# A change to a kernel

A Trainium2 kernel in raw Bass. Each change is traced through the code before it is run; then its result is given, and at the end why.

## The inputs

From the reference program:

~~~python
kernel_name = 'mk_decoder_preln_d1_seqx_r4_4fdc66'
~~~

The reference program's inputs, by name, type and shape:

~~~text
x: float32 [16, 256, 256]
ctx_1024: float32 [16, 77, 256]
L0_attn_W: float32 [256, 768]
L0_xattn_Wq: float32 [256, 256]
L0_xattn_bq: float32 [256]
L0_xattn_Wk: float32 [256, 256]
L0_xattn_bk: float32 [256]
L0_xattn_Wv: float32 [256, 256]
L0_xattn_bv: float32 [256]
L0_ffn_Wfc_s: float32 [256, 1024]
L0_ffn_bfc_s: float32 [1024]
L0_ffn_Wproj_s: float32 [1024, 256]
L0_ffn_bproj_s: float32 [256]
L0_ffn_Wr: float32 [256, 8]
L0_ffn_Wfc: float32 [8, 256, 1024]
L0_ffn_bfc: float32 [8, 1024]
L0_ffn_Wproj: float32 [8, 1024, 256]
L0_ffn_bproj: float32 [8, 256]
~~~

## The kernel

This version passes the check below. Parts that the changes do not touch are left out, as marked.

~~~python
from contextlib import ExitStack
import concourse.bass as bass
from concourse import mybir
F32 = mybir.dt.float32
F16 = mybir.dt.float16
I32 = mybir.dt.int32
U32 = mybir.dt.uint32
ALU = mybir.AluOpType
ACT = mybir.ActivationFunctionType
AX = mybir.AxisListType
ds = bass.ds
P = 128
LN_EPS = 1e-5
ATTN_EPS = 1e-6
W_SCALE = 256.0
A_SCALE = 16.0
UNSCALE = 1.0 / (W_SCALE * A_SCALE)
LAG = 4
SLOTS = 4
LAST = 4
CONVERT_FROM = 3
def decoder_layer(nc, x, ctx_in, attn_w, wq_in, bq_in, wk_in, bk_in, wv_in, bv_in,
                  fc_s, bfc_s, proj_s, bproj_s, wr_in, fc, bfc, proj, bproj, out):
    B, S, D = x.shape
    CK = ctx_in.shape[1]
    E, _, H = fc.shape
    T = B * S
    TB = S // P
    TILES = T // P
    DK = D // P
    FC = H // P
    BLK = S
    NSH = T // BLK
    NRT = 2 * T // BLK + E - 1
    NBLK = NSH + NRT
    ROW = D + E + 1
    HALVES = 2 * (E + 1)
    SCALE = float(D) ** -0.5
    CONVERT_END = 8
    LOOPS = (NRT - 4) // SLOTS
    assert CONVERT_FROM + LAST < CONVERT_END < NSH - 2 and CONVERT_END % 2 == 0
    PADS = 3
    PAD_STEPS = NRT // PADS
    assert NRT % 4 == 3 and NRT % PADS == 0 and PAD_STEPS == B - 3
    assert S == 256 and D == 256 and H == 1024 and CK <= P
    rows_dram = nc.dram_tensor("rows_by_expert", [NRT * BLK, ROW], F32).ap()
    x2_dram = nc.dram_tensor("x2_residual", [T, D], F32).ap()
    def tiles_of(ap, b):
        return ap.rearrange("(b t p) n -> b p t n", t=TB, p=P)[ds(b, 1)].rearrange("b p t n -> p (b t) n")
    out_rows = out.rearrange("b s d -> (b s) d")
    x_rows = x.rearrange("b s d -> (b s) d")
    with ExitStack() as stack:
        def sb(name, shape, dt):
            return stack.enter_context(nc.sbuf_tensor(name, shape, dt))
        def pb(name, shape, dt=F32):
            return stack.enter_context(nc.psum_tensor(name, shape, dt))
        def sem(name):
            return stack.enter_context(nc.semaphore(name))
# ... lines 59 to 65 left out
        ident = sb("ident", [P, P], F32)
        ident16 = sb("ident16", [P, P], F16)
        earlier = sb("earlier", [P, P], F16)
# ... lines 69 to 71 left out
        bq = bias_cols[:, NB1:NB1 + DK]
        bk = bias_cols[:, NB1 + DK:NB1 + 2 * DK]
# ... lines 74 to 92 left out
        FW = ROW * TB + 512 + 1024 + 512 + 1024 + 1024 + 256
        fbuf = sb("expert_buffers", [P, FW], F32)
        at = [0]
        def cut(n):
            at[0] += n
            return fbuf[:, at[0] - n:at[0]]
# ... lines 99 to 110 left out
        regions = [[tail1, 0, 4096], [tail2, 0, 4096], [fbuf, 0, FW]]
        def lend(n, pattern=None, **dims):
            for r in regions:
                if r[2] - r[1] >= n:
                    r[1] += n
                    ap = r[0][:, r[1] - n:r[1]]
                    return ap.rearrange(pattern, **dims) if pattern else ap
            raise ValueError("no room")
        proj16 = lend(DK * 4 * D).bitcast(F16).rearrange("p (k l n) -> p k l n", k=DK, l=2)
        wk = lend(DK * D, "p (k n) -> p k n", k=DK)
        wv = lend(DK * D, "p (k n) -> p k n", k=DK)
        xn = [lend(TB * D, "p (t n) -> p t n", t=TB) for _ in range(3)]
        xnT = [lend(DK * S).bitcast(F16).rearrange("p (k l n) -> p k l n", k=DK, l=2) for _ in range(2)]
        xnT.append(lend(DK * S, "p (k n) -> p k n", k=DK))
        expk = lend(TB * D, "p (t n) -> p t n", t=TB)
        expq = lend(DK * S, "p (k n) -> p k n", k=DK)
        kfeat = lend(TB * D, "p (t n) -> p t n", t=TB)
        qfeatT = lend(DK * S, "p (k n) -> p k n", k=DK)
        q2T = lend(DK * S, "p (k n) -> p k n", k=DK)
        vones = lend(TB * (D + 1), "p (t n) -> p t n", t=TB)
        state = lend(DK * (D + 1), "p (k n) -> p k n", k=DK)
        ctx_sb = lend(D)
        ctxT = lend(DK * CK, "p (k n) -> p k n", k=DK)
        k2T = lend(DK * CK, "p (k n) -> p k n", k=DK)
        v2 = lend(D)
        bv = lend(D)
        prob = lend(TB * CK, "p (t n) -> p t n", t=TB)
        probT = lend(S)
        wr = lend(DK * E, "p (k n) -> p k n", k=DK)
        pad_row = lend(ROW)
        bias_rows = lend(P)
        flat_stage = [stage1[:, :], stage2[:, :, :].rearrange("p c n -> p (c n)")]
        route = [[tail2, 0, 4096]]
        def scratch(n):
            route[0][1] += n
            return tail2[:, route[0][1] - n:route[0][1]]
        TE = TILES * E
        def te(ap):
            return ap.rearrange("p (t e) -> p t e", e=E)
        hot = [te(scratch(TE)) for _ in range(2)]
        gated = te(scratch(TE))
        picked = scratch(TE).bitcast(F16)[:, 0:TE]
        iota_te = te(scratch(TE))
        iota_i = scratch(TE).bitcast(I32)
# ... lines 155 to 176 left out
        bank0 = pb("bank0", [P, 512])
        bank_kv = pb("bank_kv", [P, 2, 512])
        bank3 = pb("bank3", [P, 512])
        bank_st = pb("bank_st", [P, 2, 512])
        bank6 = pb("bank6", [P, 512])
        bank7 = pb("bank7", [P, 512])
        tr = bank0[:, :].rearrange("p (k n) -> p k n", k=DK)
        qps = bank3[:, :].rearrange("p (k n) -> p k n", k=DK)
        q2ps = bank6[:, :].rearrange("p (k n) -> p k n", k=DK)
        ctxT_ps = bank7[:, 0:DK * CK].rearrange("p (k n) -> p k n", k=DK)
        k2T_ps = bank7[:, 256:256 + DK * CK].rearrange("p (k n) -> p k n", k=DK)
        v2_ps = bank7[:, 0:D]
        sc_ps = bank7[:, 0:TB * CK].rearrange("p (t n) -> p t n", t=TB)
        pT_ps = bank7[:, 0:S]
        pv_ps = bank_kv[:, 0, :].rearrange("p (t n) -> p t n", t=TB)
        lg_ps = bank_kv[:, 1, 0:TB * E].rearrange("p (t n) -> p t n", t=TB)
        count_ps = bank6[:, :].rearrange("p (j n) -> p j n", j=2)
        hid = [bank0, bank3]
        ypair = [bank_kv, bank_st]
        rowT_ps = bank7[:, :].bitcast(F16)
        s = {}
        for name in ("proj_loaded proj_hi proj_lo const_loaded x_loaded ctx_loaded w1_loaded w2_loaded x2_stored pads_stored "
                     "ident16_set ones_set ident_set pow_set biasT_done bias_ready "
                     "sums_step stats_step var_ready rstd_ready xn1_ready xn2_ready xn3_ready "
                     "t1_done t2_done t3_done t1_copied t2_copied t1_split t2_split t3_copied "
                     "kv_done q_done expk_ready v_copied expq_ready reluk_ready reluq_ready kfeat_ready qfeat_ready "
                     "state_done state_copied attn_done z_step x1_ready "
                     "ctxT_done ctxT_copied k2v2_done k2_ready v2_ready q2_done q2_ready "
                     "scores_done smax_step smax_ready p_ready rinv_ready pT_done pT_copied pv_done x2_ready "
                     "logits_done logits_copied max_step top_step top_ready hi_step xf_ready w1_hi w2_hi w1_lo w2_lo "
                     "route_step route_iota exp_gate counts_done picked_ready routed rows_sent "
                     "up_done gelu_done g_hi g_ready down_done y_read y_ready rowT_done xT_ready "
                     "meta_taken carried xrow_loaded x2blk_loaded b2_loaded y_stored0 y_stored1 y_added").split():
            s[name] = sem(name)
        block = stack.enter_context(nc.Block())
        def live(b):
            return not isinstance(b, int) or 0 <= b < B
        def got(eng, name, b):
            eng.wait_ge(s[name], b + 1)
        def got_if(eng, name, b):
            if isinstance(b, int):
                b = min(b, B - 1)
                if b < 0:
                    return
            eng.wait_ge(s[name], b + 1)
        def apart(eng):
            eng.wait_ge(s["ones_set"], 1)
        def steps(eng, step, first, end):
            for i in range(-2, first):
                step(i)
            with eng.Fori(first, end) as i:
                step(i)
            for i in range(end, B + LAG + 1):
                step(i)
        def half_of(i):
            if isinstance(i, int) and not LAG <= i < B:
                return 2 * E + i if i in (0, 1) else None
            return i - LAG
        def part_count(i):
            if isinstance(i, int) and not LAG <= i < B:
                return min(max(i, 0), 2)
            return i - (LAG - 2)
# ... lines 239 to 255 left out
        def is_last(G):
            return isinstance(G, int) and G == NBLK - 1
        def next_kind(G, routed):
            if is_last(G):
                return None
            return "routed" if routed or (isinstance(G, int) and G == NSH - 1) else "shared"
        w1_half = fc.rearrange("e (k p) f -> (e k) p f", p=P)
        w2_half = proj.rearrange("e (h c p) n -> (e h) p c n", p=P, c=4)
        @block.sync
        def _(sp):
            def load(dst, src):
                sp.dma_start(dst, src).then_inc(s["const_loaded"], 16)
            sp.dma_start(rows[:, 0:TB, 0:D], tiles_of(x_rows, 0)).then_inc(s["x_loaded"], 16)
            for k in range(DK):
                rows_k = slice(k * P, (k + 1) * P)
                sp.dma_start(flat_stage[k][:, 0:3 * D], attn_w[rows_k, :]).then_inc(s["proj_loaded"], 16)
                sp.dma_start(flat_stage[k][:, 3 * D:4 * D], wq_in[rows_k, :]).then_inc(s["proj_loaded"], 16)
            load(wk, wk_in.rearrange("(k p) n -> p k n", p=P))
            load(wv, wv_in.rearrange("(k p) n -> p k n", p=P))
            load(wr, wr_in.rearrange("(k p) n -> p k n", p=P))
            load(bias_rows[0:E * FC, :], bfc.rearrange("e (c p) -> (e c) p", p=P))
            load(bias_rows[E * FC:NB1, :], bfc_s.rearrange("(c p) -> c p", p=P))
            load(bias_rows[NB1:NB1 + DK, :], bq_in.rearrange("(k p) -> k p", p=P))
            load(bias_rows[NB1 + DK:NB1 + 2 * DK, :], bk_in.rearrange("(k p) -> k p", p=P))
            load(bv, bv_in.rearrange("(a n) -> a n", a=1).broadcast_to([P, D]))
            w1_shared = fc_s.rearrange("(k p) f -> k p f", p=P)
            w2_shared = proj_s.rearrange("(h c p) n -> h p c n", p=P, c=4)
            def load_half(half, before):
                shared = isinstance(half, int) and half >= 2 * E
                a = w1_shared[half - 2 * E] if shared else w1_half[ds(half, 1)].rearrange("a p f -> p (a f)")
                c = w2_shared[half - 2 * E] if shared else w2_half[ds(half, 1)].rearrange("a p c n -> p (a c) n")
                sp.wait_ge(s["w1_lo"], before)
                sp.dma_start(stage1[:, :], a).then_inc(s["w1_loaded"], 16)
                sp.wait_ge(s["w2_lo"], before)
                sp.dma_start(stage2[:, :, :], c).then_inc(s["w2_loaded"], 16)
            def step(i):
                if isinstance(i, int) and i == 0:
                    sp.wait_ge(s["proj_lo"], 1)
                if (half := half_of(i)) is not None:
                    load_half(half, part_count(i))
                if not isinstance(i, int) or 1 <= i <= PAD_STEPS:
                    n = i - 1
                    sp.dma_start(rows_dram.rearrange("(n q p) w -> n p q w", p=P, q=PADS * TB)[ds(n, 1)]
                                 .rearrange("n p q w -> p (n q) w"),
                                 pad_row.rearrange("p (q w) -> p q w", q=1).broadcast_to([P, PADS * TB, ROW]))\
                        .then_inc(s["pads_stored"], 16)
                b = i + 3
                if (isinstance(b, int) and 1 <= b < B) or not isinstance(b, int):
                    sp.wait_ge(s["x_loaded"], b * 16)
                    sp.dma_start(rows[:, ds(b * TB, TB), 0:D], tiles_of(x_rows, b)).then_inc(s["x_loaded"], 16)
                if live(i - 1):
                    b = i - 1
                    sp.wait_ge(s["ctxT_done"], b)
                    sp.dma_start(ctx_sb[0:CK, :], ctx_in[ds(b, 1)].rearrange("b s d -> s (b d)"))\
                        .then_inc(s["ctx_loaded"], 16)
                if live(i - 3):
                    b = i - 3
                    got(sp, "x2_ready", b)
                    sp.wait_ge(s["x2_stored"], b * 16)
                    sp.dma_start(tiles_of(x2_dram, b), rows[:, ds(b * TB, TB), 0:D])\
                        .then_inc(s["x2_stored"], 16)
# ... lines 317 to 320 left out
            def load_b2(G, e):
                sp.wait_ge(s["y_read"], G)
                src = bproj_s.rearrange("(a n) -> a n", a=1) if isinstance(e, int) else bproj[ds(e, 1)]
                sp.dma_start(b2blk, src.broadcast_to([P, D])).then_inc(s["b2_loaded"], 16)
            def finish_shared(G, parity):
                got(sp, "y_ready", G)
                sp.dma_start(tiles_of(out_rows, G), ybuf[parity]).then_inc(s[f"y_stored{parity}"], 16)
            def shared_block(G, parity):
                if isinstance(G, int) and G == 0:
                    sp.wait_ge(s["x2_stored"], B * 16)
                else:
                    sp.wait_ge(s["y_ready"], G)
                sp.dma_start(x2blk, tiles_of(x2_dram, G)).then_inc(s["x2blk_loaded"], 16)
                load_b2(G, E)
                if not (isinstance(G, int) and G == 0):
                    finish_shared(G - 1, 1 - parity)
# ... lines 337 to 346 left out
            def load_rows(n):
                sp.wait_ge(s["meta_taken"], n)
                sp.dma_start(xrow, tiles_of(rows_dram, n)).then_inc(s["xrow_loaded"], 16)
            def expert_of(n):
                return sp.value_load(blk_expert[0:1, ds(n, 1)], min_val=0, max_val=E - 1)
# ... lines 352 to 361 left out
        def _(pool):
            pool.memset(minus_half[:, :], -0.5)
            pool.memset(pad_row, 0.0).then_inc(s["pow_set"], 1)
            pool.memset(ident[:, :], 0.0).then_inc(s["pow_set"], 1)
            pool.memset(earlier[:, :], 1.0).then_inc(s["pow_set"], 1)
            pool.wait_ge(s["pow_set"], 2)
# ... lines 368 to 373 left out
            pool.wait_ge(s["ident_set"], 1)
            pool.tensor_copy(ident16[:, :], ident[:, :]).then_inc(s["ident16_set"], 1)
            def convert_lo(half, before):
                pool.wait_ge(s["w1_hi"], before + 1)
                pool.tensor_tensor(w1[:, ds(half * 2048 + 1024, 1024)], stage1[:, :], w1[:, ds(half * 2048, 1024)],
                                   ALU.subtract).then_inc(s["w1_lo"], 1)
            def step(i):
                if (half := half_of(i)) is not None:
                    convert_lo(half, part_count(i))
                if not isinstance(i, int) or i < B + LAG - 1:
                    pool.wait_ge(s["var_ready"], i + 3)
                    pool.tensor_tensor(rstd[:, :], var_eps[:, :], minus_half[:, :], ALU.pow)\
                        .then_inc(s["rstd_ready"], 1)
# ... lines 387 to 406 left out
            def add_block(n, slot):
# ... lines 408 to 416 left out
                for t in range(TB):
                    pool.indirect_dma_start(
                        out=out_rows, out_offset=bass.IndirectOffsetOnAxis(ap=token[slot][:, t:t + 1].bitcast(U32), axis=0),
                        in_=ybuf[slot % 2][:, t, :], in_offset=None, bounds_check=last_token, oob_is_err=False,
                        compute_op=ALU.add).then_inc(s["y_added"], 16)
            add_block(0, 0)
            with pool.Fori(0, (NRT - 3) // SLOTS) as j:
# ... lines 424 to 429 left out
        def _(act):
            def copy(dst, src, name):
                act.activation(dst, src, ACT.Copy).then_inc(s[name], 1)
            def convert_w1(half, before):
                act.wait_ge(s["w1_loaded"], (before + 1) * 16)
                act.activation(w1[:, ds(half * 2048, 1024)], stage1[:, :], ACT.Copy, scale=W_SCALE)
                act.activation(stage1[:, :], stage1[:, :], ACT.Copy, scale=W_SCALE).then_inc(s["w1_hi"], 1)
            def convert_w2(half, before):
                act.wait_ge(s["w2_loaded"], (before + 1) * 16)
                act.activation(w2[:, ds(half * 2048, 1024)], flat_stage[1], ACT.Copy, scale=W_SCALE)\
                    .then_inc(s["w2_hi"], 1)
            def step(i):
                if live(i):
                    got(act, "t1_done", i)
                    act.activation(xnT[0][:, :, 0, :], tr, ACT.Copy, scale=A_SCALE).then_inc(s["t1_copied"], 1)
                if live(i - 1):
                    got(act, "state_done", i - 1)
                    copy(state, bank_st[:, :, 0:D + 1], "state_copied")
                if (half := half_of(i)) is not None:
                    convert_w1(half, part_count(i))
                if live(i - 3):
                    b = i - 3
                    got(act, "smax_ready", b)
                    got_if(act, "pT_done", b - 1)
                    for t in range(TB):
                        op = act.activation(prob[:, t, :], sc_ps[:, t, :], ACT.Exp, bias=nbias[:, t:t + 1],
                                            scale=SCALE, accum_out=psum_p[:, t:t + 1])
                    op.then_inc(s["p_ready"], 1)
                if (half := half_of(i)) is not None:
                    convert_w2(half, part_count(i))
                if live(i):
                    got(act, "kv_done", i)
                    got_if(act, "kfeat_ready", i - 1)
                    act.activation(expk, bank_kv[:, :, 0:D], ACT.Exp, scale=UNSCALE).then_inc(s["expk_ready"], 1)
                    got_if(act, "state_done", i - 1)
                    act.activation(kfeat, bank_kv[:, :, 0:D], ACT.Relu, scale=UNSCALE).then_inc(s["reluk_ready"], 1)
                    act.activation(vones[:, :, 0:D], bank_kv[:, :, D:2 * D], ACT.Copy, scale=UNSCALE)\
                        .then_inc(s["v_copied"], 1)
                    got(act, "q_done", i)
                    got_if(act, "qfeat_ready", i - 1)
                    act.activation(expq, qps, ACT.Exp, scale=UNSCALE).then_inc(s["expq_ready"], 1)
                if live(i - 3):
                    got(act, "pT_done", i - 3)
                    got_if(act, "pv_done", i - 4)
                    copy(probT[0:CK, :], pT_ps[0:CK, :], "pT_copied")
                if live(i - 2):
                    got(act, "t2_done", i - 2)
                    act.activation(xnT[1][:, :, 0, :], tr, ACT.Copy, scale=A_SCALE).then_inc(s["t2_copied"], 1)
                if live(i):
                    got_if(act, "attn_done", i - 1)
                    act.activation(qfeatT, qps, ACT.Relu, scale=UNSCALE).then_inc(s["reluq_ready"], 1)
                if live(i - 2):
                    got(act, "ctxT_done", i - 2)
                    copy(ctxT, ctxT_ps, "ctxT_copied")
                if isinstance(i, int) and i == B + LAG - 1:
                    got(act, "rowT_done", 0)
                    copy(xT[0].rearrange("p k l n -> p (k l n)"), rowT_ps, "xT_ready")
                if live(i - 4):
                    got(act, "t3_done", i - 4)
                    copy(xnT[2], tr, "t3_copied")
                if isinstance(i, int) and i == 0:
                    act.wait_ge(s["biasT_done"], 1)
                    copy(bias_cols[:, :], bank6[:, 0:NB1 + 2 * DK], "bias_ready")
                    act.wait_ge(s["bias_ready"], 1)
                if live(i - 2):
                    got(act, "k2v2_done", i - 2)
                    for m in range(DK):
                        op = act.activation(k2T[:, m, :], k2T_ps[:, m, :], ACT.Identity, bias=bk[:, m:m + 1])
                    op.then_inc(s["k2_ready"], 1)
                    got(act, "q2_done", i - 2)
                    for m in range(DK):
                        op = act.activation(q2T[:, m, :], q2ps[:, m, :], ACT.Identity, bias=bq[:, m:m + 1],
                                            scale=UNSCALE)
                    op.then_inc(s["q2_ready"], 1)
            act.wait_ge(s["proj_loaded"], 2 * DK * 16)
            for k in range(DK):
                op = act.activation(proj16[:, k, 0, :], flat_stage[k], ACT.Copy, scale=W_SCALE)
            op.then_inc(s["proj_hi"], 1)
            steps(act, step, LAG + 1, B)
            act.wait_ge(s["route_step"], 1)
            act.activation(edlog, dlog, ACT.Exp).then_inc(s["exp_gate"], 1)
            def convert_last(half, w, stage, loaded, done):
                act.wait_ge(s[loaded], (HALVES - 2 * E + half + 1) * 16)
                act.activation(w[:, half * 2048:half * 2048 + 1024], stage, ACT.Copy, scale=W_SCALE).then_inc(s[done], 1)
            def body(G, parity, routed, before, at_start=False, slot=0, prior=None):
                e = E
                if routed:
                    e = act.value_load(blk_expert[0:1, ds(G - NSH, 1)], min_val=0, max_val=E - 1)
                for f in range(FC):
# ... lines 519 to 522 left out
                    act.activation(g32[f % 2], hid[f % 2][:, 0:BLK], ACT.Gelu_apprx_tanh, bias=bias,
                                   scale=UNSCALE).then_inc(s["gelu_done"], 1)
                    if f == 5 and not is_last(G):
                        got(act, "rowT_done", G + 1)
# ... lines 527 to 536 left out
        def _(dve):
            route_count = [0]
            def chain(op, name, count, own=False):
                op.then_inc(s[name], 1)
                if own:
                    apart(dve)
                dve.wait_ge(s[name], count)
            def layer_norm(n, b):
                got_if(dve, f"t{n + 1}_done", b - 1)
                if n == 2:
                    got_if(dve, "xf_ready", b - 1)
                for t in range(TB):
                    r = rows[:, ds(b * TB + t, 1), 0:D].rearrange("p a n -> p (a n)")
                    op = dve.tensor_scalar(xn[n][:, t, :], r, mv[:, n, t, 0:1],
                                           rstd[:, n * TB + t:n * TB + t + 1], ALU.subtract, ALU.mult)
                op.then_inc(s[f"xn{n + 1}_ready"], 1)
            def split_lo(n):
                dve.scalar_tensor_tensor(xnT[n][:, :, 1, :], tr, A_SCALE, xnT[n][:, :, 0, :], ALU.mult, ALU.subtract)\
                    .then_inc(s[f"t{n + 1}_split"], 1)
            def step(i):
# ... lines 557 to 564 left out
                for n, b in ((1, i - 2), (2, i - 4), (0, i + 1)):
                    if live(b):
                        layer_norm(n, b)
                if isinstance(i, int) and i == -1:
                    dve.wait_ge(s["proj_hi"], 1)
                    for k in range(DK):
                        op = dve.scalar_tensor_tensor(proj16[:, k, 1, :], flat_stage[k], W_SCALE, proj16[:, k, 0, :],
                                                      ALU.mult, ALU.subtract)
                    op.then_inc(s["proj_lo"], 1)
                if live(i - 3):
                    b = i - 3
                    got(dve, "scores_done", b)
                    got_if(dve, "p_ready", b - 1)
                    chain(dve.reduce_max(nmax[:, :], sc_ps, AX.X, negate=True), "smax_step", b + 1)
                    dve.tensor_scalar(nbias[:, :], nmax[:, :], SCALE, None, ALU.mult).then_inc(s["smax_ready"], 1)
                if live(i - 4):
                    b = i - 4
# ... lines 582 to 585 left out
                    chain(dve.tensor_scalar(hi, xn[2], A_SCALE, None, ALU.mult), "hi_step", b + 1)
                    dve.scalar_tensor_tensor(lo, xn[2], A_SCALE, hi, ALU.mult, ALU.subtract).then_inc(s["xf_ready"], 1)
                if live(i - 5):
                    b = i - 5
# ... lines 590 to 604 left out
                if live(i):
                    got(dve, "reluk_ready", i)
                    dve.scalar_tensor_tensor(kfeat, expk, 1.0, kfeat, ALU.min, ALU.add).then_inc(s["kfeat_ready"], 1)
                if live(i - 2):
                    got(dve, "t2_copied", i - 2)
# ... lines 610 to 623 left out
                if live(i):
                    got(dve, "reluq_ready", i)
                    dve.scalar_tensor_tensor(qfeatT, expq, 1.0, qfeatT, ALU.min, ALU.add).then_inc(s["qfeat_ready"], 1)
                if live(i - 3):
                    b = i - 3
# ... lines 629 to 635 left out
                if norms:
# ... lines 637 to 648 left out
                            op = dve.bn_aggr(mv[:, n, t, :], stats[:, n, t, :])
                    chain(op, "stats_step", i + 3)
                    dve.tensor_scalar(var_eps[:, :].rearrange("p (n t) -> p n t", n=3), mv[:, :, :, 1], LN_EPS, None,
                                      ALU.add).then_inc(s["var_ready"], 1)
                if live(i - 2):
                    b = i - 2
                    got(dve, "k2_ready", b)
                    dve.tensor_tensor(v2[0:CK, :], v2_ps[0:CK, :], bv[0:CK, :], ALU.add).then_inc(s["v2_ready"], 1)
            dve.memset(mv[:, :, :, :], 1.0)
            dve.memset(vones[:, :, D:D + 1], 1.0)
            dve.memset(ones16[:, :], 1.0).then_inc(s["ones_set"], 1)
            dve.wait_ge(s["ones_set"], 1)
            steps(dve, step, LAG + 2, B - 2)
            def then(op):
                route_count[0] += 1
                chain(op, "route_step", route_count[0])
            def over_e(ap):
                return ap.rearrange("p (t a) -> p t a", a=1).broadcast_to([P, TILES, E])
            dve.wait_ge(s["top_ready"], B)
            then(dve.tensor_tensor(dlog, top[:, :, 1], top[:, :, 0], ALU.subtract))
            dve.wait_ge(s["route_iota"], 4)
            dve.tensor_copy(iota_te.rearrange("p t e -> p (t e)"), iota_i)
# ... lines 671 to 723 left out
            def evacuate(G, parity, shared, prior=None):
# ... lines 725 to 739 left out
                if shared:
                    dve.wait_ge(s["x2blk_loaded"], 16 * (G + 1))
                    dve.tensor_tensor(ybuf[parity], ybuf[parity], x2blk, ALU.add).then_inc(s["y_ready"], 1)
                else:
                    for t in range(TB):
                        op = dve.tensor_scalar(ybuf[parity][:, t, :], ybuf[parity][:, t, :], gate[parity][:, t:t + 1], None, ALU.mult)
                    op.then_inc(s["y_ready"], 1)
            def split_last(half, w, stage, ready, done, chunk):
                dve.wait_ge(s[ready], HALVES - 2 * E + half + 1)
                cols = slice(chunk * 512, chunk * 512 + 512)
                op = dve.scalar_tensor_tensor(w[:, half * 2048 + 1024:half * 2048 + 2048][:, cols], stage[:, cols], W_SCALE,
                                              w[:, half * 2048:half * 2048 + 1024][:, cols], ALU.mult, ALU.subtract)
                if chunk == 1:
                    op.then_inc(s[done], 1)
            def body(G, parity, routed, before, at_start=False, slot=-1, prior=None):
                for f in range(FC):
                    c = FC * G + f
# ... lines 757 to 787 left out
        def _(pe):
            def tile(t):
                return slice(t * P, (t + 1) * P)
            def transpose_norm(n):
                for t in range(TB):
                    for k in range(DK):
                        op = pe.transpose(tr[:, k, tile(t)], xn[n][:, t, tile(k)], ident[:, :])
                return op
            PASSES = ((0, 0), (0, 1), (1, 0))
            def project_q(dst, first, x):
                for m in range(DK):
                    for k in range(DK):
                        for a, c in PASSES:
                            op = pe.matmul(dst[:, m, :], proj16[:, k, c, first + m * P:first + (m + 1) * P],
                                           x[:, k, a, :], start=(k, a, c) == (0, 0, 0), stop=(k, a, c) == (DK - 1, 1, 0))
                return op
            def transpose_rows(source):
                for k in range(DK):
                    for part in range(2):
                        for t in range(TB):
                            at = ((k * 2 + part) * TB + t) * P
                            op = pe.transpose(rowT_ps[:, at:at + P], source(t, part, k), ident16[:, :])
                op.then_inc(s["rowT_done"], 1)
            def shared_source(G):
                def source(t, part, k):
                    at = part * D + k * P
                    return rows16[:, ds(G * TB + t, 1), at:at + P].rearrange("p a n -> p (a n)")
                return source
            def step(i):
                if live(i):
                    got(pe, "xn1_ready", i)
                    got_if(pe, "t3_copied", i - 5)
                    transpose_norm(0).then_inc(s["t1_done"], 1)
                if live(i - 1):
                    b = i - 1
                    got(pe, "kfeat_ready", b)
                    got(pe, "v_copied", b)
                    got_if(pe, "x1_ready", b - 1)
                    for m in range(DK):
                        for t in range(TB):
                            op = pe.matmul(bank_st[:, m, 0:D + 1], kfeat[:, t, tile(m)], vones[:, t, :],
                                           start=t == 0, stop=t == TB - 1)
                    op.then_inc(s["state_done"], 1)
                if live(i - 3):
                    b = i - 3
                    got(pe, "q2_ready", b)
                    got(pe, "v2_ready", b)
                    for t in range(TB):
                        for m in range(DK):
                            op = pe.matmul(sc_ps[:, t, :], q2T[:, m, tile(t)], k2T[:, m, :], start=m == 0, stop=m == DK - 1)
                    op.then_inc(s["scores_done"], 1)
                if live(i):
                    if isinstance(i, int) and i == 0:
                        pe.wait_ge(s["proj_lo"], 1)
                    got(pe, "t1_split", i)
                    got_if(pe, "x2_ready", i - 4)
                    got_if(pe, "logits_copied", i - 5)
                    for t in range(TB):
                        for k in range(DK):
                            for a, c in PASSES:
                                op = pe.matmul(bank_kv[:, t, :], xnT[0][:, k, a, tile(t)], proj16[:, k, c, D:3 * D],
                                               start=(k, a, c) == (0, 0, 0), stop=(k, a, c) == (DK - 1, 1, 0))
                    op.then_inc(s["kv_done"], 1)
                    got_if(pe, "reluq_ready", i - 1)
                    op = project_q(qps, 0, xnT[0])
                    op.then_inc(s["q_done"], 1)
                if isinstance(i, int) and i == 0:
                    pe.wait_ge(s["const_loaded"], 8 * 16)
                    n = NB1 + 2 * DK
                    pe.transpose(bank6[:, 0:n], bias_rows[0:n, :], ident[0:n, 0:n]).then_inc(s["biasT_done"], 1)
                if live(i - 3):
                    got(pe, "p_ready", i - 3)
                    for t in range(TB):
                        op = pe.transpose(pT_ps[0:CK, tile(t)], prob[:, t, :], ident[:, :])
                    op.then_inc(s["pT_done"], 1)
                if live(i - 2):
                    got(pe, "xn2_ready", i - 2)
                    got_if(pe, "t1_split", i)
                    transpose_norm(1).then_inc(s["t2_done"], 1)
                if live(i - 1):
# ... lines 868 to 870 left out
                    for t in range(TB):
                        for m in range(DK):
                            op = pe.matmul(bank_st[:, t, 0:D + 1], qfeatT[:, m, tile(t)], state[:, m, :],
                                           start=m == 0, stop=m == DK - 1)
                    op.then_inc(s["attn_done"], 1)
                if live(i - 2):
                    b = i - 2
                    pe.wait_ge(s["ctx_loaded"], (b + 1) * 16)
                    got_if(pe, "pT_copied", b - 1)
                    for k in range(DK):
                        op = pe.transpose(ctxT_ps[:, k, :], ctx_sb[0:CK, tile(k)], ident[0:CK, 0:CK])
                    op.then_inc(s["ctxT_done"], 1)
                if live(i - 3):
                    b = i - 3
                    got(pe, "pT_copied", b)
                    got_if(pe, "v_copied", i)
                    for t in range(TB):
                        op = pe.matmul(pv_ps[:, t, :], probT[0:CK, tile(t)], v2[0:CK, :], start=True, stop=True)
                    op.then_inc(s["pv_done"], 1)
                if isinstance(i, int) and i == B + LAG - 1:
                    pe.wait_ge(s["ident16_set"], 1)
                    got(pe, "k2_ready", B - 1)
                    got(pe, "v2_ready", B - 1)
                    got(pe, "pT_copied", B - 1)
                    got(pe, "xf_ready", 0)
                    transpose_rows(shared_source(0))
                if live(i - 4):
                    got(pe, "xn3_ready", i - 4)
                    got_if(pe, "t2_split", i - 2)
                    transpose_norm(2).then_inc(s["t3_done"], 1)
                if live(i - 2):
                    b = i - 2
                    got(pe, "ctxT_copied", b)
                    for m in range(DK):
                        for k in range(DK):
                            pe.matmul(k2T_ps[:, m, :], wk[:, k, tile(m)], ctxT[:, k, :], start=k == 0, stop=k == DK - 1)
                    for k in range(DK):
                        op = pe.matmul(v2_ps[0:CK, :], ctxT[:, k, :], wv[:, k, :], start=k == 0, stop=k == DK - 1)
                    op.then_inc(s["k2v2_done"], 1)
                    got(pe, "t2_split", b)
                    if isinstance(b, int) and b == 0:
                        pe.wait_ge(s["bias_ready"], 1)
                    got_if(pe, "q2_ready", b - 1)
                    op = project_q(q2ps, 3 * D, xnT[1])
                    op.then_inc(s["q2_done"], 1)
                if live(i - 4):
                    got(pe, "t3_copied", i - 4)
                    got_if(pe, "v_copied", i)
                    for t in range(TB):
                        for k in range(DK):
                            op = pe.matmul(lg_ps[:, t, :], xnT[2][:, k, tile(t)], wr[:, k, :], start=k == 0, stop=k == DK - 1)
                    op.then_inc(s["logits_done"], 1)
            pe.wait_ge(s["ident_set"], 1)
            steps(pe, step, LAG + 1, B)
            xrow16 = xrow.bitcast(F16)
            def routed_source(t, part, k):
                at = part * D + k * P
                return xrow16[:, t, at:at + P]
            def up(G, parity, e, f):
                c = FC * G + f
                if not (isinstance(c, int) and c < 2):
                    pe.wait_ge(s["gelu_done"], c - 1)
                x = xT[parity]
                for k in range(DK):
                    w_hi, w_lo = (w1[:, ds(e * 4096 + (k * 2048 + part * 1024 + f * P), P)] for part in range(2))
                    pe.matmul(hid[f % 2][:, 0:BLK], w_hi, x[:, k, 0, :], start=k == 0, stop=False)
                    pe.matmul(hid[f % 2][:, 0:BLK], w_hi, x[:, k, 1, :], start=False, stop=False)
                    op = pe.matmul(hid[f % 2][:, 0:BLK], w_lo, x[:, k, 0, :], start=False, stop=k == DK - 1)
                op.then_inc(s["up_done"], 1)
# ... lines 940 to 952 left out
            held = [E]
            def body(G, parity, routed, before, at_start=False, slot=0, prior=None):
                def expert_of(n):
                    return pe.value_load(blk_expert[0:1, ds(n, 1)], min_val=0, max_val=E - 1)
# ... lines 957 to 996 left out
_INS = ['x', 'ctx_1024', 'L0_attn_W', 'L0_xattn_Wq', 'L0_xattn_bq', 'L0_xattn_Wk', 'L0_xattn_bk', 'L0_xattn_Wv',
        'L0_xattn_bv', 'L0_ffn_Wfc_s', 'L0_ffn_bfc_s', 'L0_ffn_Wproj_s', 'L0_ffn_bproj_s', 'L0_ffn_Wr',
        'L0_ffn_Wfc', 'L0_ffn_bfc', 'L0_ffn_Wproj', 'L0_ffn_bproj']
def kernel(**inputs):
# ... lines 1001 to 1005 left out
    for name in _INS:
        a = np.ascontiguousarray(inputs[name])
        arrays["in_" + name] = a
        args.append(nc.dram_tensor("in_" + name, a.shape, mybir.dt.from_np(a.dtype), kind="ExternalInput").ap())
    out = nc.dram_tensor("out", inputs["x"].shape, F32, kind="ExternalOutput").ap()
# ... lines 1011 to 1014 left out
~~~

## The check

Each version is built for the chip and then run in the instruction-level simulator with its race detector on. The run must end, and the outputs must be finite and agree with the reference within bounds. A version can fail by a data race, a semaphore race, a deadlock, NaN or inf, wrong values, a read of memory that it has not written, or a refusal by the build. The simulator fills memory that was never written with NaN and refuses most reads of bytes that still belong to an earlier tile.

## Change 1, to the kernel above

~~~diff
--- before.py
+++ after.py
@@ -35,7 +35,7 @@
     NBLK = NSH + NRT
     ROW = D + E + 1
     HALVES = 2 * (E + 1)
-    SCALE = float(D) ** -0.5
+    SCALE = float(D) ** -0.5 / (A_SCALE * A_SCALE)
     CONVERT_END = 8
     LOOPS = (NRT - 4) // SLOTS
     assert CONVERT_FROM + LAST < CONVERT_END < NSH - 2 and CONVERT_END % 2 == 0
@@ -116,7 +116,8 @@
                     ap = r[0][:, r[1] - n:r[1]]
                     return ap.rearrange(pattern, **dims) if pattern else ap
             raise ValueError("no room")
-        proj16 = lend(DK * 4 * D).bitcast(F16).rearrange("p (k l n) -> p k l n", k=DK, l=2)
+        proj16 = lend(DK * 3 * D).bitcast(F16).rearrange("p (k l n) -> p k l n", k=DK, l=2)
+        fold = lend(DK * D, "p (k n) -> p k n", k=DK)
         wk = lend(DK * D, "p (k n) -> p k n", k=DK)
         wv = lend(DK * D, "p (k n) -> p k n", k=DK)
         xn = [lend(TB * D, "p (t n) -> p t n", t=TB) for _ in range(3)]
@@ -126,12 +127,14 @@
         expq = lend(DK * S, "p (k n) -> p k n", k=DK)
         kfeat = lend(TB * D, "p (t n) -> p t n", t=TB)
         qfeatT = lend(DK * S, "p (k n) -> p k n", k=DK)
-        q2T = lend(DK * S, "p (k n) -> p k n", k=DK)
         vones = lend(TB * (D + 1), "p (t n) -> p t n", t=TB)
         state = lend(DK * (D + 1), "p (k n) -> p k n", k=DK)
         ctx_sb = lend(D)
         ctxT = lend(DK * CK, "p (k n) -> p k n", k=DK)
-        k2T = lend(DK * CK, "p (k n) -> p k n", k=DK)
+        key16 = lend(DK * CK).bitcast(F16).rearrange("p (k l n) -> p k l n", k=DK, l=2)
+        row16 = lend(CK).bitcast(F16).rearrange("p (l n) -> p l n", l=2)
+        sixteen = lend(P // 2).bitcast(F16)
+        fold_cols = lend(2 * DK + 1)
         v2 = lend(D)
         bv = lend(D)
         prob = lend(TB * CK, "p (t n) -> p t n", t=TB)
@@ -139,6 +142,11 @@
         wr = lend(DK * E, "p (k n) -> p k n", k=DK)
         pad_row = lend(ROW)
         bias_rows = lend(P)
+        wq = xn[1]
+        wkT, wqT = xnT[2], xn[2]
+        key_bias = fold_cols[:, 0:DK]
+        row_cols = fold_cols[:, DK:2 * DK]
+        row_bias = fold_cols[:, 2 * DK:2 * DK + 1]
         flat_stage = [stage1[:, :], stage2[:, :, :].rearrange("p c n -> p (c n)")]
         route = [[tail2, 0, 4096]]
         def scratch(n):
@@ -182,7 +190,10 @@
         bank7 = pb("bank7", [P, 512])
         tr = bank0[:, :].rearrange("p (k n) -> p k n", k=DK)
         qps = bank3[:, :].rearrange("p (k n) -> p k n", k=DK)
-        q2ps = bank6[:, :].rearrange("p (k n) -> p k n", k=DK)
+        wT_ps = [bank7[:, :].rearrange("p (k n) -> p k n", k=DK), bank6[:, :].rearrange("p (k n) -> p k n", k=DK)]
+        fold_ps = bank7[:, :].rearrange("p (k n) -> p k n", k=DK)
+        cols_ps = bank6[:, 0:2 * DK + 1]
+        row_ps = bank7[:, 256 + DK * CK:256 + DK * CK + CK]
         ctxT_ps = bank7[:, 0:DK * CK].rearrange("p (k n) -> p k n", k=DK)
         k2T_ps = bank7[:, 256:256 + DK * CK].rearrange("p (k n) -> p k n", k=DK)
         v2_ps = bank7[:, 0:D]
@@ -201,7 +212,8 @@
                      "t1_done t2_done t3_done t1_copied t2_copied t1_split t2_split t3_copied "
                      "kv_done q_done expk_ready v_copied expq_ready reluk_ready reluq_ready kfeat_ready qfeat_ready "
                      "state_done state_copied attn_done z_step x1_ready "
-                     "ctxT_done ctxT_copied k2v2_done k2_ready v2_ready q2_done q2_ready "
+                     "wkT_done wqT_done wkT_copied wqT_copied fold_done cols_done fold_ready sixteen_set "
+                     "ctxT_done ctxT_copied k2v2_done key_hi v2_ready key_ready "
                      "scores_done smax_step smax_ready p_ready rinv_ready pT_done pT_copied pv_done x2_ready "
                      "logits_done logits_copied max_step top_step top_ready hi_step xf_ready w1_hi w2_hi w1_lo w2_lo "
                      "route_step route_iota exp_gate counts_done picked_ready routed rows_sent "
@@ -269,7 +281,7 @@
             for k in range(DK):
                 rows_k = slice(k * P, (k + 1) * P)
                 sp.dma_start(flat_stage[k][:, 0:3 * D], attn_w[rows_k, :]).then_inc(s["proj_loaded"], 16)
-                sp.dma_start(flat_stage[k][:, 3 * D:4 * D], wq_in[rows_k, :]).then_inc(s["proj_loaded"], 16)
+            load(wq, wq_in.rearrange("(k p) n -> p k n", p=P))
             load(wk, wk_in.rearrange("(k p) n -> p k n", p=P))
             load(wv, wv_in.rearrange("(k p) n -> p k n", p=P))
             load(wr, wr_in.rearrange("(k p) n -> p k n", p=P))
@@ -445,6 +457,9 @@
                 if live(i - 1):
                     got(act, "state_done", i - 1)
                     copy(state, bank_st[:, :, 0:D + 1], "state_copied")
+                if isinstance(i, int) and i == 1:
+                    act.wait_ge(s["wqT_done"], 1)
+                    copy(wqT, wT_ps[1], "wqT_copied")
                 if (half := half_of(i)) is not None:
                     convert_w1(half, part_count(i))
                 if live(i - 3):
@@ -491,19 +506,23 @@
                     act.wait_ge(s["biasT_done"], 1)
                     copy(bias_cols[:, :], bank6[:, 0:NB1 + 2 * DK], "bias_ready")
                     act.wait_ge(s["bias_ready"], 1)
+                    act.wait_ge(s["wkT_done"], 1)
+                    copy(wkT, wT_ps[0], "wkT_copied")
+                if isinstance(i, int) and i == 1:
+                    act.wait_ge(s["fold_done"], 1)
+                    act.activation(fold, fold_ps, ACT.Copy, scale=A_SCALE)
+                    act.wait_ge(s["cols_done"], 1)
+                    act.activation(fold_cols, cols_ps, ACT.Copy, scale=A_SCALE).then_inc(s["fold_ready"], 1)
+                    act.wait_ge(s["fold_ready"], 1)
                 if live(i - 2):
                     got(act, "k2v2_done", i - 2)
                     for m in range(DK):
-                        op = act.activation(k2T[:, m, :], k2T_ps[:, m, :], ACT.Identity, bias=bk[:, m:m + 1])
-                    op.then_inc(s["k2_ready"], 1)
-                    got(act, "q2_done", i - 2)
-                    for m in range(DK):
-                        op = act.activation(q2T[:, m, :], q2ps[:, m, :], ACT.Identity, bias=bq[:, m:m + 1],
-                                            scale=UNSCALE)
-                    op.then_inc(s["q2_ready"], 1)
-            act.wait_ge(s["proj_loaded"], 2 * DK * 16)
+                        act.activation(key16[:, m, 0, :], k2T_ps[:, m, :], ACT.Identity, bias=key_bias[:, m:m + 1])
+                    act.activation(row16[0:1, 0, :], row_ps[0:1, :], ACT.Identity, bias=row_bias[0:1, :])\
+                        .then_inc(s["key_hi"], 1)
+            act.wait_ge(s["proj_loaded"], DK * 16)
             for k in range(DK):
-                op = act.activation(proj16[:, k, 0, :], flat_stage[k], ACT.Copy, scale=W_SCALE)
+                op = act.activation(proj16[:, k, 0, :], flat_stage[k][:, 0:3 * D], ACT.Copy, scale=W_SCALE)
             op.then_inc(s["proj_hi"], 1)
             steps(act, step, LAG + 1, B)
             act.wait_ge(s["route_step"], 1)
@@ -543,6 +562,8 @@
                 dve.wait_ge(s[name], count)
             def layer_norm(n, b):
                 got_if(dve, f"t{n + 1}_done", b - 1)
+                if n == 1 and isinstance(b, int) and b == 0:
+                    dve.wait_ge(s["cols_done"], 1)
                 if n == 2:
                     got_if(dve, "xf_ready", b - 1)
                 for t in range(TB):
@@ -568,7 +589,7 @@
                 if isinstance(i, int) and i == -1:
                     dve.wait_ge(s["proj_hi"], 1)
                     for k in range(DK):
-                        op = dve.scalar_tensor_tensor(proj16[:, k, 1, :], flat_stage[k], W_SCALE, proj16[:, k, 0, :],
+                        op = dve.scalar_tensor_tensor(proj16[:, k, 1, :], flat_stage[k][:, 0:3 * D], W_SCALE, proj16[:, k, 0, :],
                                                       ALU.mult, ALU.subtract)
                     op.then_inc(s["proj_lo"], 1)
                 if live(i - 3):
@@ -652,10 +673,16 @@
                                       ALU.add).then_inc(s["var_ready"], 1)
                 if live(i - 2):
                     b = i - 2
-                    got(dve, "k2_ready", b)
+                    got(dve, "key_hi", b)
+                    for m in range(DK):
+                        dve.scalar_tensor_tensor(key16[:, m, 1, :], k2T_ps[:, m, :], key_bias[:, m:m + 1],
+                                                 key16[:, m, 0, :], ALU.add, ALU.subtract)
+                    dve.scalar_tensor_tensor(row16[0:1, 1, :], row_ps[0:1, :], row_bias[0:1, :], row16[0:1, 0, :],
+                                             ALU.add, ALU.subtract).then_inc(s["key_ready"], 1)
                     dve.tensor_tensor(v2[0:CK, :], v2_ps[0:CK, :], bv[0:CK, :], ALU.add).then_inc(s["v2_ready"], 1)
             dve.memset(mv[:, :, :, :], 1.0)
             dve.memset(vones[:, :, D:D + 1], 1.0)
+            dve.memset(sixteen, A_SCALE).then_inc(s["sixteen_set"], 1)
             dve.memset(ones16[:, :], 1.0).then_inc(s["ones_set"], 1)
             dve.wait_ge(s["ones_set"], 1)
             steps(dve, step, LAG + 2, B - 2)
@@ -813,6 +840,27 @@
                     at = part * D + k * P
                     return rows16[:, ds(G * TB + t, 1), at:at + P].rearrange("p a n -> p (a n)")
                 return source
+            def transpose_weight(dst, w):
+                for k in range(DK):
+                    for m in range(DK):
+                        op = pe.transpose(dst[:, m, tile(k)], w[:, k, tile(m)], ident[:, :])
+                return op
+            def fold_weights():
+                pe.wait_ge(s["wkT_copied"], 1)
+                pe.wait_ge(s["wqT_copied"], 1)
+                for m in range(DK):
+                    for k in range(DK):
+                        op = pe.matmul(fold_ps[:, m, :], wkT[:, k, tile(m)], wqT[:, k, :], start=k == 0, stop=k == DK - 1)
+                op.then_inc(s["fold_done"], 1)
+                for col, w, bias in ((0, wqT, bk), (DK, wkT, bq)):
+                    for m in range(DK):
+                        for k in range(DK):
+                            pe.matmul(cols_ps[:, col + m:col + m + 1], w[:, k, tile(m)], bias[:, k:k + 1],
+                                      start=k == 0, stop=k == DK - 1)
+                for k in range(DK):
+                    op = pe.matmul(cols_ps[0:1, 2 * DK:2 * DK + 1], bq[:, k:k + 1], bk[:, k:k + 1],
+                                   start=k == 0, stop=k == DK - 1)
+                op.then_inc(s["cols_done"], 1)
             def step(i):
                 if live(i):
                     got(pe, "xn1_ready", i)
@@ -830,11 +878,18 @@
                     op.then_inc(s["state_done"], 1)
                 if live(i - 3):
                     b = i - 3
-                    got(pe, "q2_ready", b)
+                    got(pe, "t2_split", b)
+                    got(pe, "key_ready", b)
                     got(pe, "v2_ready", b)
-                    for t in range(TB):
-                        for m in range(DK):
-                            op = pe.matmul(sc_ps[:, t, :], q2T[:, m, tile(t)], k2T[:, m, :], start=m == 0, stop=m == DK - 1)
+                    if isinstance(b, int) and b == 0:
+                        pe.wait_ge(s["sixteen_set"], 1)
+                    for t in range(TB):
+                        for l in range(2):
+                            pe.matmul(sc_ps[:, t, :], sixteen[0:1, :], row16[0:1, l, :], start=l == 0, stop=False)
+                        for k in range(DK):
+                            for a, c in PASSES:
+                                op = pe.matmul(sc_ps[:, t, :], xnT[1][:, k, a, tile(t)], key16[:, k, c, :],
+                                               start=False, stop=(k, a, c) == (DK - 1, 1, 0))
                     op.then_inc(s["scores_done"], 1)
                 if live(i):
                     if isinstance(i, int) and i == 0:
@@ -852,9 +907,13 @@
                     op = project_q(qps, 0, xnT[0])
                     op.then_inc(s["q_done"], 1)
                 if isinstance(i, int) and i == 0:
-                    pe.wait_ge(s["const_loaded"], 8 * 16)
+                    pe.wait_ge(s["const_loaded"], 9 * 16)
                     n = NB1 + 2 * DK
                     pe.transpose(bank6[:, 0:n], bias_rows[0:n, :], ident[0:n, 0:n]).then_inc(s["biasT_done"], 1)
+                    transpose_weight(wT_ps[0], wk).then_inc(s["wkT_done"], 1)
+                if isinstance(i, int) and i == 1:
+                    pe.wait_ge(s["bias_ready"], 1)
+                    transpose_weight(wT_ps[1], wq).then_inc(s["wqT_done"], 1)
                 if live(i - 3):
                     got(pe, "p_ready", i - 3)
                     for t in range(TB):
@@ -877,6 +936,8 @@
                     b = i - 2
                     pe.wait_ge(s["ctx_loaded"], (b + 1) * 16)
                     got_if(pe, "pT_copied", b - 1)
+                    if isinstance(b, int) and b == 0:
+                        pe.wait_ge(s["fold_ready"], 1)
                     for k in range(DK):
                         op = pe.transpose(ctxT_ps[:, k, :], ctx_sb[0:CK, tile(k)], ident[0:CK, 0:CK])
                     op.then_inc(s["ctxT_done"], 1)
@@ -889,7 +950,7 @@
                     op.then_inc(s["pv_done"], 1)
                 if isinstance(i, int) and i == B + LAG - 1:
                     pe.wait_ge(s["ident16_set"], 1)
-                    got(pe, "k2_ready", B - 1)
+                    got(pe, "key_ready", B - 1)
                     got(pe, "v2_ready", B - 1)
                     got(pe, "pT_copied", B - 1)
                     got(pe, "xf_ready", 0)
@@ -903,16 +964,14 @@
                     got(pe, "ctxT_copied", b)
                     for m in range(DK):
                         for k in range(DK):
-                            pe.matmul(k2T_ps[:, m, :], wk[:, k, tile(m)], ctxT[:, k, :], start=k == 0, stop=k == DK - 1)
+                            pe.matmul(k2T_ps[:, m, :], fold[:, k, tile(m)], ctxT[:, k, :], start=k == 0, stop=k == DK - 1)
+                    for k in range(DK):
+                        pe.matmul(row_ps[0:1, :], row_cols[:, k:k + 1], ctxT[:, k, :], start=k == 0, stop=k == DK - 1)
                     for k in range(DK):
                         op = pe.matmul(v2_ps[0:CK, :], ctxT[:, k, :], wv[:, k, :], start=k == 0, stop=k == DK - 1)
                     op.then_inc(s["k2v2_done"], 1)
-                    got(pe, "t2_split", b)
-                    if isinstance(b, int) and b == 0:
-                        pe.wait_ge(s["bias_ready"], 1)
-                    got_if(pe, "q2_ready", b - 1)
-                    op = project_q(q2ps, 3 * D, xnT[1])
-                    op.then_inc(s["q2_done"], 1)
+                if isinstance(i, int) and i == 1:
+                    fold_weights()
                 if live(i - 4):
                     got(pe, "t3_copied", i - 4)
                     got_if(pe, "v_copied", i)
~~~

### Trace

1. Hunks in order.
   - SCALE is divided by 256.
   - proj16 shrinks to three D columns and fold is added. q2T and k2T go; key16, row16, sixteen and fold_cols come. wq aliases xn[1], wqT aliases xn[2], wkT aliases xnT[2].
   - q2ps goes. wT_ps uses bank7 and bank6, fold_ps bank7, cols_ps bank6, row_ps bank7.
   - k2_ready, q2_done and q2_ready go; key_hi, key_ready, fold_ready, cols_done and others come.
   - SP: wq moves to const_loaded.
   - ACT: copies wqT at i=1 and wkT at i=0, writes fold and fold_cols at i=1, and writes key16/row16 high halves in place of k2T and q2T.
   - DVE: waits cols_done before xn[1] of b=0, writes the low halves, sets sixteen.
   - PE: weight transposes, fold_weights, scores from xnT[1] and key16, a row matmul. The trailing wait on t2_split and project_q go.

2. Algebra. fold[c,x] is the sum over j of Wk[c,j]Wq[x,j], times 16. key_bias is 16·Wq·bk, row_cols is 16·Wk·bq, row_bias is 16·bq·bk. The score is (16·xn)(16·key) plus 16·(16·row), which is 256 times the old one, and SCALE divides by 256. The values agree.

3. Counts. const_loaded has wq, wk, wv, wr, four bias_rows loads and bv: nine, against `9 * 16`. proj_loaded has one load per k, two in all, against `DK * 16`. Both match.

4. Space. proj16 plus fold is 1536+512 = 2048 words, as proj16 was, so the tail regions hold what they held. In fbuf q2T's 512 words leave and row16, sixteen and fold_cols add little, so total use falls. Offsets in fbuf shift, and the later expert buffers' cuts lie in omitted lines, so new overlaps there cannot be decided. CK is `ctx_in.shape[1]`, 77 by the input list; row_ps needs 256+3·CK ≤ 512, and 256+3·77 = 487 fits.

5. Are the aliases overwritten early? wq is read by PE at i=1. xn[1] is first written by DVE at i=2 after `dve.wait_ge(s["cols_done"], 1)`, and cols_done follows that transpose in PE order. xn[2] and xnT[2] are first written for b=0 at i=4, after the same wait or after t3_done. Closed.

6. Banks 6 and 7 in set-up. Bank6 holds the bias transpose; PE waits bias_ready before writing wq's transpose there. fold_weights waits wkT_copied and wqT_copied before reusing both banks. ctxT of b=0 waits fold_ready. The row_bias matmul writes only partition 0 of column 4, but the full wq transpose wrote the other partitions, so the full read of cols_ps finds written bytes.

7. Deadlock at i=1? ACT waits wqT_done after t1_copied(1) and the state copy. PE reaches that transpose after kv(1) and q(1), which need t1_split(1) and reluq_ready(0), neither produced by ACT after its wait in the printed lines. ACT later waits fold_done, which PE posts from copies already made. No cycle appears.

8. key16 and row16 reuse. ACT writes them for b after k2v2_done(b). PE issued scores(b-1) earlier in that same step, and the Trainium skill's TensorE page states that matmuls complete in program order. DVE's low halves follow key_hi. PE's next bank7 write, scores(b), waits key_ready and v2_ready. Closed.

9. xnT[1] now lives one step longer: scores(b) read it at i=b+3. ACT overwrites it after t2_done(b+1), issued by PE after scores(b) in that step. Closed.

10. The removed block took `got(pe, "t2_split", b)` with it, at the end of PE step i with b=i-2. That wait also protected bank0, since transposes 1, 2 and 3 all write `tr`. Which waits now stand between transpose 2 of one step and transpose 1 of the next?
    - Steady state, i=6: t2(4) is written; t3(2) then waits `got_if(pe, "t2_split", i - 2)`, value 5. At i=7, t1(7) waits t3_copied(2). Ordered.
    - i=2: t2(0) is written to bank0. live(i-4) is false, so no t3 wait runs. PE goes on to attn(1), ctxT(0), and k2v2(0), which waits ctxT_copied(0).
    - i=3: t1(3) waits `got(pe, "xn1_ready", i)`, value 4, and `got_if(pe, "t3_copied", i - 5)` with b=-2, which returns with no wait. It then writes bank0. The new t2_split(0) wait stands in scores(0), after this write.

11. Does something else imply that DVE finished split_lo(1) for b=0? That read of `tr` follows `got(dve, "t2_copied", i - 2)` in DVE step 2. xn1_ready's fourth increment comes from the layer_norm loop, (0, i+1) = (0,3), near the head of DVE step 2, before kfeat(2) and the split. So it proves nothing. ctxT_copied(0) is an ACT increment after ACT's t2 copy: it orders ACT's read of bank0, but not DVE's. attn(1) at i=2 has its wait lines omitted; its inputs qfeatT(1) and state(1) come from DVE step 1 and ACT step 2 before the t2 copy. fold_ready is earlier still. kv(2) precedes t2(0). No printed edge from the split reaches t1(3).

12. The same gap occurs once more: t2(1) at i=3, then t1(4) at i=4, with t3_copied(-1) skipped and t2_split(1) waited only afterwards. From i=5 the t3 chain covers it; in the tail t1 is no longer live.

13. PE writes all of bank0 while DVE may still read it. The Trainium skill's PSUM page says a TensorE write against a VectorE access of one bank and quadrant must be held apart by a semaphore, and is otherwise a collision. The missing order is fixed by the code and does not depend on timing, so a race detector that follows waits should report it at the second or third step. If the write lands first, the low half would also be wrong. The unresolved item of step 4 ranks lower. The forecast is a data race on bank0 between PE's transpose of xn[0] for b=3 and DVE's split of t2 for b=0.

Verdict before the run: it fails with a data race (chance of passing: 8 in 100).

### Result

The version failed with a data race.

~~~text
PsumBankConflict: PSUM bank conflict (core 0): PE WRITE(bank0) and the earlier DVE READ(bank0) both use PSUM bank 0, partitions 0-31, and nothing orders them: the earlier instruction is DVE instruction #55 and engine PE is only synchronized with DVE instructions through #53.
Prior Instruction I-2504 : DVE TensorScalarPtr wait:S[t2_copied]>=1 out=[dt.float16@w2_parts_set+26880:[[36864, 128], [512, 2], [1, 256]]] in=[dt.float32@bank0_set:[[512, 128], [1, 512]], 16, dt.float16@w2_parts_set+26624:[[36864, 128], [512, 2], [1, 256]]] op0=AluOpType.mult reverse0=False op1=AluOpType.subtract reverse1=False apply_transpose=False is_tensor_scalar_addr=False is_scalar_tensor_tensor=True is_tensor_tensor_scan=False negate_second_output=False  update:S[t2_split]++1
Current Instruction I-5137 :  PE Matmult wait:S[xn1_ready]>=4 out=[dt.float32@bank0_set:[[512, 128], [1, 128]]] in=[dt.float32@ident_set:[[128, 128], [1, 128]], dt.float32@w1_parts_set+15360:[[18432, 128], [1, 128]]] start_tensor_calc=True stop_tensor_calc=True is_transpose=True tile_size=(128, 128) tile_position=(0, 0) 
~~~

## Trying a fix

Steps 10 to 12 found it: I-2504 is DVE #55, split_lo reading bank0 for `t2_split` 1; I-5137 is PE's t1(3), at `xn1_ready` 4, knowing DVE only through #53. The wait belongs before t1, where it also covers t1(4) after t2(1).

~~~diff
--- before.py
+++ after.py
@@ -866,4 +866,5 @@
                     got(pe, "xn1_ready", i)
                     got_if(pe, "t3_copied", i - 5)
+                    got_if(pe, "t2_split", i - 3)
                     transpose_norm(0).then_inc(s["t1_done"], 1)
                 if live(i - 1):
~~~

At i=3 and i=4 the new wait asks for counts 1 and 2, so t1 follows the split that reads bank0; later the t3 chain already implies it. The split belongs to DVE's previous step, and the old kernel waited for it one step earlier in PE order, so no cycle should arise. Unsettled risks are the shifted lends in fbuf under the left-out expert cuts, and the numerical bounds. A pass is likely. Chance of passing: 80 in 100.

The patched version passed the check.

The run confirms that a wait for the split before `transpose_norm(0)` cures the fault, and the rest of the change stays; the patched version was not run on a chip. The forecast's doubts over the fbuf cuts, which rest on left-out lines, and over the bounds drew no objection. From i=5 the wait adds no order. Restoring `got(pe, "t2_split", b)` after `k2v2_done` would mend it too. No part of the change is given up.

## Why change 1 failed

By the Trainium skill's PSUM page, accesses by two engines to one bank and quadrant must be ordered, reads included. Before the change, `got(pe, "t2_split", b)`, ahead of `project_q` at the end of the PE step, supplied that order. A chip is exposed as well: an overlap raises `PSUM_COLLISION` and can corrupt the read, and a PE write that lands before the read gives a wrong low half.

The trace in hindsight. The verdict was right. Steps 10 and 11 decided it: they name the deleted wait, the skipped `t3_copied` guard and the pair in the message.

Step 11 left open the omitted waits of attn(1); the message settles that they did not supply the order.

Step 4's doubt rested on the left-out cuts. The patched version has the same layout, and the check does not object to it.

Step 12's second gap follows from the printed lines but was not run separately. The same added wait closes it.

To carry over. When a change deletes or moves a semaphore wait along with the instructions it served, list every later access, reads included, that the wait also guarded, and look for another wait that still orders it. Run the first trips by hand, where `got_if` guards with a negative index vanish.
